# A change to a kernel

A Trainium2 kernel in raw Bass. Each change is traced through the code before it is run; then its result is given, and at the end why.

## The inputs

From the reference program:

~~~python
kernel_name = 'mk_adj_preln_d2_adj_128_8f1b4a'
~~~

The reference program's inputs, by name, type and shape:

~~~text
x: float32 [16, 1024, 128]
adj: float32 [1024, 1024]
L0_gnn_weight: float32 [128, 128]
L0_gnn_bias: float32 [128]
L1_gnn_w3_w: float32 [128, 256]
L1_gnn_w3_b: float32 [128]
L1_gnn_u3_w: float32 [128, 128]
L1_gnn_u3_b: float32 [128]
L1_gnn_w4_w: float32 [128, 256]
L1_gnn_w4_b: float32 [128]
L1_gnn_w5_w: float32 [128, 256]
L1_gnn_w5_b: float32 [128]
L1_gnn_u5_w: float32 [128, 128]
L1_gnn_u5_b: float32 [128]
~~~

## The kernel

This version passes the check below. Lines that stand in the diff are not repeated here, as marked.

~~~python
import concourse.bass as bass
from concourse import mybir
from contextlib import ExitStack
def gnn_kernel(nc, x, adj, w0, b0, w3, b3, u3, c3, w4, b4, w5, b5, u5, c5, out):
    F32 = mybir.dt.float32
    F32R = mybir.dt.float32r
    I32 = mybir.dt.int32
    ACT = mybir.ActivationFunctionType
    ALU = mybir.AluOpType
    BATCHES, NODES, D = x.shape
    P = 128
    BLOCKS = NODES // P
    HALF = NODES // 2
    HB = BLOCKS // 2
    PAIRS = BATCHES // 2
    STEPS = 5
    HRS = 2 + 2 * STEPS
    LAST = HRS - 1
    QS = 2 * STEPS
    EPS = 1e-5
# ... lines 21 to 27 stand in the diff
    ctx = ExitStack()
    with ctx:
        def sb(name, shape, dt=F32):
            return ctx.enter_context(nc.sbuf_tensor(name, shape, dt))
        def two(name, shape, dt=F32):
            return [sb(f"{name}_{s}", shape, dt) for s in range(2)]
        def bank(name):
            return ctx.enter_context(nc.psum_tensor(name, [P, HALF], F32))
        def sem(name):
# ... lines 37 to 46 stand in the diff
        BZ, BR, BV, B0 = range(4)
        bias_in = sb("bias_in", [P, 6])
        bias = sb("bias", [P, 4])
        x_in = two("x_in", [P, BLOCKS, D])
        x1 = two("x1", [P, BLOCKS, D])
        y = two("y", [P, BLOCKS, D])
        nh_hi = two("nh_hi", [P, BLOCKS, D], F32R)
        nh_lo = two("nh_lo", [P, BLOCKS, D], F32R)
        h = two("h", [P, NODES])
        h_hi = two("h_hi", [P, NODES], F32R)
        h_lo = two("h_lo", [P, NODES], F32R)
        z = two("z", [P, NODES])
        stats = two("stats", [P, BLOCKS, 6])
        mean2 = two("mean2", [P, BLOCKS])
        gap = two("gap", [P, BLOCKS])
        rstd = two("rstd", [P, BLOCKS])
        var_eps = two("var_eps", [P, BLOCKS])
        newton = two("newton", [P, BLOCKS])
        shift = two("shift", [P, BLOCKS])
        m_hi = sb("m_hi", [P, NODES], F32R)
        m_lo = sb("m_lo", [P, NODES], F32R)
        hu = sb("hu", [P, NODES])
        rh = sb("rh", [P, NODES])
# ... lines 70 to 82 stand in the diff
        w_hi_done = sem("w_hi_done")
        w_lo_done = sem("w_lo_done")
        bias_done = sem("bias_done")
        adjT_done = sem("adjT_done")
        adj_hi_done = sem("adj_hi_done")
        adj_lo_done = sem("adj_lo_done")
# ... lines 89 to 95 stand in the diff
        v_done = sem("v_done")
        l0_done = sem("l0_done")
        yT_done = sem("yT_done")
        m_hi_done = sem("m_hi_done")
        nh_hi_done = sem("nh_hi_done")
        hu_copied = sem("hu_copied")
        r_ready = sem("r_ready")
        z_ready = sem("z_ready")
        rh_hi_done = sem("rh_hi_done")
        cand_ready = sem("cand_ready")
        h_hi_done = sem("h_hi_done")
        l0_ready = sem("l0_ready")
        y0_ready = sem("y0_ready")
        y_copied = sem("y_copied")
        m_lo_done = sem("m_lo_done")
        nh_lo_done = sem("nh_lo_done")
        r_sum = sem("r_sum")
        z_sum = sem("z_sum")
        rh_done = sem("rh_done")
        rh_lo_done = sem("rh_lo_done")
        diff_done = sem("diff_done")
        zdiff_done = sem("zdiff_done")
        h_ready = sem("h_ready")
        h_lo_done = sem("h_lo_done")
        x1_ready = sem("x1_ready")
        out_ready = sem("out_ready")
        stats_done = sem("stats_done")
        halves_done = sem("halves_done")
        gap_done = sem("gap_done")
        var_done = sem("var_done")
        shift_done = sem("shift_done")
        y1_ready = sem("y1_ready")
        rsqrt_op = sem("rsqrt_op")
        def cols(half):
            return slice(half * HALF, (half + 1) * HALF)
        def blks(half):
            return slice(half * HB, (half + 1) * HB)
# ... lines 133 to 157 stand in the diff
        @block.sync
        def _(sp):
            def load_x(p, slot):
                sp.dma_start(x_in[slot][:, :, :].rearrange("p b d -> p (b d)"),
                             x_dram[bass.ds(2 * p + slot, 1), :, :].rearrange("n p f -> p (n f)")
                             ).then_inc(x_loaded[slot], 16)
            def store(p, slot):
# ... lines 165 to 177 stand in the diff
                for slot in range(2):
                    sp.wait_ge(x1_ready, 2 * (2 * p + slot + 1))
                    load_x(p + 1, slot)
                for slot in range(2):
                    store(p, slot)
            for slot in range(2):
                store(PAIRS - 1, slot)
            for slot in range(2):
                sp.wait_ge(stored[slot], 16 * (PAIRS + 1))
        @block.gpsimd
        def _(pool):
            pool.memset(ident[:, :], 0.0).then_inc(ident_done, 1)
            pool.wait_ge(ident_done, 1)
            pool.affine_select(out=ident[:, :], in_=ident[:, :], compare_op=ALU.not_equal, fill=1.0, base=0,
                               pattern=[[-1, P]], channel_multiplier=1).then_inc(ident_done, 1)
# ... lines 193 to 216 stand in the diff
                        pe.wait_ge(nh_hi_done, 2 * g + k // HB + 1)
                        pe.wait_ge(nh_lo_done, 2 * g + k // HB + 1)
                    for n, (a, b) in enumerate(((nh_hi, adj_hi), (nh_hi, adj_lo), (nh_lo, adj_hi))):
                        last = nc.tensor.matmul(ps_m[half][:, :], a[slot][:, k, :], b[:, k, cols(half)],
                                                start=(k == 0 and n == 0), stop=(k == BLOCKS - 1 and n == 2))
                if blocks[-1] == BLOCKS - 1:
                    last.then_inc(big_done, 1)
            def product(bank_out, w, a_hi, a_lo, half, start=True, stop=True):
                c = cols(half)
# ... lines 226 to 238 stand in the diff
                pe.wait_ge(y1_ready, n + 1)
                for half in range(2):
                    for k in range(HB):
                        last = nc.tensor.transpose(ps_v[half][:, k * P:(k + 1) * P],
                                                   y[slot][:, half * HB + k, :], ident[:, :])
                    last.then_inc(yT_done, 1)
            def finish_candidate(q):
                for half in range(2):
                    pe.wait_ge(rh_hi_done, 2 * q + half + 1)
                    pe.wait_ge(rh_lo_done, 2 * q + half + 1)
# ... lines 249 to 262 stand in the diff
                    transpose_h(other, ps_v)
# ... lines 264 to 269 stand in the diff
                    transpose_h(other, ps_v)
                big(slot, g, 1, range(HB, BLOCKS))
# ... lines 272 to 296 stand in the diff
                for half in range(2):
                    product(ps_u[half], UZR, h_hi[slot], h_lo[slot], half).then_inc(hu_done, 1)
                    pe.wait_ge(m_hi_done, 2 * g + half + 1)
                    pe.wait_ge(m_lo_done, 2 * g + half + 1)
# ... lines 301 to 307 stand in the diff
                if j == 2:
                    pe.wait_ge(y_copied, 2 * n_l0(p, 2))
                elif pending == "step":
                    pe.wait_ge(nh_hi_done, 2 * (g + 2))
                    pe.wait_ge(nh_lo_done, 2 * (g + 2))
                for half in range(2):
                    product(ps_v[half], WV, m_hi, m_lo, half, stop=False)
# ... lines 315 to 343 stand in the diff
                for b in range(HB):
                    last = nc.scalar.activation(y[slot][:, b, :], source[:, b, :], ACT.Identity,
                                                bias=shift[slot][:, b:b + 1], scale=rstd[slot][:, b:b + 1])
                last.then_inc(y0_ready, 1)
                for half, ready in enumerate((y0_ready, y1_ready)):
# ... lines 349 to 354 stand in the diff
            def candidate(q):
                for half in range(2):
# ... lines 357 to 376 stand in the diff
                    normalise(p, 0, 1)
                elif j in (1, 2):
                    normalise(p, 1, other)
                elif not final:
                    normalise(p + 1, 0, 0)
                round_m(g, 1)
                if j in (1, 2):
                    for half in range(2):
# ... lines 385 to 400 stand in the diff
                for half in range(2):
                    act.wait_ge(hu_done, 2 * q + half + 1)
                    nc.scalar.activation(hu[:, cols(half)], ps_u[half][:, :], ACT.Copy).then_inc(hu_copied, 1)
                for half in range(2):
                    c = cols(half)
                    act.wait_ge(r_sum, 2 * q + half + 1)
                    nc.scalar.activation(rh[:, c], rh[:, c], ACT.Sigmoid, bias=bias[:, BR:BR + 1]
                                         ).then_inc(r_ready, 1)
                for half in range(2):
                    c = cols(half)
                    act.wait_ge(rh_done, 2 * q + half + 1)
                    nc.scalar.activation(rh_hi[:, c], rh[:, c], ACT.Copy).then_inc(rh_hi_done, 1)
# ... lines 413 to 443 stand in the diff
                for b in range(BLOCKS):
                    last = nc.vector.bn_stats(stats[slot][:, b, :], source[slot][:, b, :])
                last.then_inc(stats_done, 1)
                dve.wait_ge(stats_done, n + 1)
                st = stats[slot]
                nc.vector.tensor_add(mean2[slot][:, :], st[:, :, 1], st[:, :, 4])
                nc.vector.tensor_sub(gap[slot][:, :], st[:, :, 1], st[:, :, 4])
                nc.vector.tensor_add(var_eps[slot][:, :], st[:, :, 2], st[:, :, 5]).then_inc(halves_done, 1)
                dve.wait_ge(halves_done, n + 1)
                nc.vector.scalar_tensor_tensor(out=gap[slot][:, :], in0=gap[slot][:, :], scalar=0.25,
                                               in1=gap[slot][:, :], op0=ALU.mult, op1=ALU.mult
                                               ).then_inc(gap_done, 1)
                dve.wait_ge(gap_done, n + 1)
                nc.vector.scalar_tensor_tensor(out=var_eps[slot][:, :], in0=var_eps[slot][:, :], scalar=1.0 / D,
                                               in1=gap[slot][:, :], op0=ALU.mult, op1=ALU.add
                                               ).then_inc(var_done, 1)
                dve.wait_ge(var_done, n + 1)
                v, t, r = var_eps[slot], newton[slot], rstd[slot]
                c = RSQRT_OPS * n
                nc.vector.tensor_scalar(v[:, :], v[:, :], EPS, None, ALU.add).then_inc(rsqrt_op, 1)
                dve.wait_ge(rsqrt_op, c + 1)
                nc.vector.tensor_scalar(r[:, :].bitcast(I32), v[:, :].bitcast(I32), -0.5, RSQRT_GUESS,
                                        ALU.mult, ALU.add).then_inc(rsqrt_op, 1)
                for k in range(NEWTON_STEPS):
                    dve.wait_ge(rsqrt_op, c + 3 * k + 2)
                    nc.vector.tensor_mul(t[:, :], r[:, :], r[:, :]).then_inc(rsqrt_op, 1)
                    dve.wait_ge(rsqrt_op, c + 3 * k + 3)
                    nc.vector.scalar_tensor_tensor(out=t[:, :], in0=t[:, :], scalar=-0.5, in1=v[:, :],
                                                   op0=ALU.mult, op1=ALU.mult).then_inc(rsqrt_op, 1)
                    dve.wait_ge(rsqrt_op, c + 3 * k + 4)
                    nc.vector.scalar_tensor_tensor(out=r[:, :], in0=t[:, :], scalar=1.5, in1=r[:, :],
                                                   op0=ALU.add, op1=ALU.mult).then_inc(rsqrt_op, 1)
                dve.wait_ge(rsqrt_op, c + RSQRT_OPS)
                nc.vector.scalar_tensor_tensor(out=shift[slot][:, :], in0=mean2[slot][:, :], scalar=-0.5,
                                               in1=rstd[slot][:, :], op0=ALU.mult, op1=ALU.mult
                                               ).then_inc(shift_done, 1)
                dve.wait_ge(shift_done, n + 1)
                for b in range(HB, BLOCKS):
                    last = nc.vector.tensor_scalar(y[slot][:, b, :], source[slot][:, b, :], r[:, b:b + 1],
                                                   shift[slot][:, b:b + 1], ALU.mult, ALU.add)
                last.then_inc(y1_ready, 1)
            def split_y(g, slot):
                for half in range(2):
                    dve.wait_ge(nh_hi_done, 2 * g + half + 1)
                    nc.vector.scalar_tensor_tensor(out=flat(nh_lo[slot], half), in0=flat(y[slot], half),
                                                   scalar=0.0, in1=flat(nh_hi[slot], half).bitcast(F32),
                                                   op0=ALU.max, op1=ALU.subtract).then_inc(nh_lo_done, 1)
            def rest_m(g, half):
# ... lines 492 to 503 stand in the diff
                    nc.vector.tensor_mul(cand[:, c], cand[:, c], z[slot][:, c]).then_inc(zdiff_done, 1)
                for half in range(2):
# ... lines 506 to 537 stand in the diff
                    for half in range(2):
# ... lines 539 to 553 stand in the diff
                    c = cols(half)
                    dve.wait_ge(hu_copied, 2 * q + half + 1)
# ... lines 556 to 562 stand in the diff
                    nc.vector.tensor_mul(rh[:, c], rh[:, c], h[slot][:, c]).then_inc(rh_done, 1)
                for half in range(2):
                    c = cols(half)
                    dve.wait_ge(rh_hi_done, 2 * q + half + 1)
                    nc.vector.tensor_sub(rh_lo[:, c], rh[:, c], rh_hi[:, c].bitcast(F32)).then_inc(rh_lo_done, 1)
                dve.wait_ge(z_done, 2 * (q + 1))
                for half in range(2):
# ... lines 570 to 581 stand in the diff
    import numpy as _np
    import concourse.bacc as _bacc
    from concourse import mybir as _mybir
    from concourse.bass_utils import run_bass_kernel_spmd as _run
    nc = _bacc.Bacc("TRN2", target_bir_lowering=False, num_devices=1)
    arrays, args = {}, []
    for name in _INS:
        a = _np.ascontiguousarray(inputs[name])
        arrays[f"in_{name}_dram"] = a
        args.append(nc.dram_tensor(f"in_{name}_dram", a.shape, _mybir.dt.from_np(a.dtype), kind="ExternalInput").ap())
    shape = inputs["x"].shape
    args.append(nc.dram_tensor("out_0_dram", shape, _mybir.dt.float32, kind="ExternalOutput").ap())
    gnn_kernel(nc, *args)
    r = _run(nc, [arrays], core_ids=[0])
    return r.results[0]["out_0_dram"]
~~~

## The check

Each version is built for the chip and then run in the instruction-level simulator with its race detector on. The run must end, and the outputs must be finite and agree with the reference within bounds. A version can fail by a data race, a semaphore race, a deadlock, NaN or inf, wrong values, a read of memory that it has not written, or a refusal by the build. The simulator fills memory that was never written with NaN and refuses most reads of bytes that still belong to an earlier tile.

## Change 1, to the kernel above

~~~diff
--- before.py
+++ after.py
@@ -21,7 +21,6 @@
     NEWTON_STEPS = 3
     RSQRT_OPS = 2 + 3 * NEWTON_STEPS
     RSQRT_GUESS = float(0x5F3759DF)
-    RING = 4
     x_dram = x.rearrange("n (p b) d -> n p (b d)", b=BLOCKS)
     out_dram = out.rearrange("n (p b) d -> n p (b d)", b=BLOCKS)
     adj_dram = adj.rearrange("(p b) m -> b p m", b=BLOCKS)
@@ -37,10 +36,9 @@
             return ctx.enter_context(nc.semaphore(name))
         adj_hi = sb("adj_hi", [P, BLOCKS, NODES], F32R)
         adj_lo = sb("adj_lo", [P, BLOCKS, NODES], F32R)
-        adj_in = sb("adj_in", [P, RING, NODES])
+        adj_in = sb("adj_in", [P, BLOCKS, NODES])
         ident = sb("ident", [P, P])
         L0, WZ, WR, WV, UZR, UV = range(6)
-        w_in = sb("w_in", [P, 8, D])
         w_raw = sb("w_raw", [P, 6, D])
         w_hi = sb("w_hi", [P, 6, D], F32R)
         w_lo = sb("w_lo", [P, 6, D], F32R)
@@ -70,13 +68,14 @@
         rh_hi = sb("rh_hi", [P, NODES], F32R)
         rh_lo = sb("rh_lo", [P, NODES], F32R)
         cand = sb("cand", [P, NODES])
+        w_in = cand[:, 0:6 * D].rearrange("p (k d) -> p k d", d=D)
         ps_m = [bank("ps_m0"), bank("ps_m1")]
         ps_v = [bank("ps_v0"), bank("ps_v1")]
         ps_u = [bank("ps_u0"), bank("ps_u1")]
         ps_r = [bank("ps_r0"), bank("ps_r1")]
-        ps_adj = ps_r + ps_v
+        ps_adj = ps_r + ps_v + ps_u
         weights_in = sem("weights_in")
-        adj_in_done = [sem(f"adj_in_done{k}") for k in range(RING)]
+        adj_in_done = [sem(f"adj_in_done{k}") for k in range(BLOCKS)]
         ident_done = sem("ident_done")
         w_sum = sem("w_sum")
         wT_done = sem("wT_done")
@@ -89,7 +88,9 @@
         x_loaded = [sem(f"x_loaded{s}") for s in range(2)]
         stored = [sem(f"stored{s}") for s in range(2)]
         big_done = sem("big_done")
-        h_done = sem("hT_done")
+        h_done = sem("h_done")
+        h0_end_done = sem("h0_end_done")
+        h1_end_done = sem("h1_end_done")
         hu_done = sem("hu_done")
         r_done = sem("r_done")
         z_done = sem("z_done")
@@ -133,25 +134,34 @@
         def flat(t, half):
             return t[:, blks(half), :].rearrange("p b d -> p (b d)")
         def pair_schedule(eng, half_round):
-            def rest_of_pair(p):
-                for j in (1, 2, 3):
-                    half_round(p, j, 0)
+            def layer0(p):
+                half_round(p, 0, 0)
+                half_round(p, 1, 0)
+            def layer1(p):
+                half_round(p, 2, 0)
+                half_round(p, 3, 0)
                 with eng.Fori(0, STEPS - 2) as i:
                     half_round(p, 4, i)
                     half_round(p, 5, i)
                 half_round(p, LAST - 1, 0)
                 half_round(p, LAST, 0)
-            half_round(0, 0, 0)
+            layer0(0)
             with eng.Fori(0, PAIRS - 1) as p:
-                rest_of_pair(p)
-                half_round(p + 1, 0, 0)
-            rest_of_pair(PAIRS - 1)
+                layer1(p)
+                layer0(p + 1)
+            layer1(PAIRS - 1)
+        def before_all(p):
+            return type(p) is int and p == 0
+        def after_all(p):
+            return type(p) is int and p == PAIRS - 1
         def n_all(p, j, i):
             return HRS * p + (j + 2 * i)
         def n_steps(p, j, i):
             return QS * p + (max(j - 2, 0) + 2 * i)
         def n_l0(p, j):
             return 2 * p + min(j, 2)
+        def n_turned(p, j, i):
+            return (HRS - 2) * p + (j - 1 + 2 * i)
         def n_norms(p, layer, slot):
             return 4 * p + 2 * layer + slot
         block = ctx.enter_context(nc.Block())
@@ -165,13 +175,17 @@
                 sp.wait_ge(out_ready, 2 * (2 * p + slot + 1))
                 sp.dma_start(out_dram[bass.ds(2 * p + slot, 1), :, :].rearrange("n p f -> p (n f)"),
                              x1[slot][:, :, :].rearrange("p b d -> p (b d)")).then_inc(stored[slot], 16)
+            load_x(0, 0)
             for b in range(BLOCKS):
-                if b >= RING:
-                    sp.wait_ge(adjT_done, 2 * (b - RING + 1))
-                sp.dma_start(adj_in[:, b % RING, :], adj_dram[b, :, :]).then_inc(adj_in_done[b % RING], 16)
-                if b == RING - 1:
-                    load_x(0, 0)
-                    load_x(0, 1)
+                sp.dma_start(adj_in[:, b, :], adj_dram[b, :, :]).then_inc(adj_in_done[b], 16)
+            load_x(0, 1)
+            for n, w in enumerate((w3, w4, w5)):
+                sp.dma_start(w_in[:, 2 * n:2 * n + 2, :], w.rearrange("o (a c) -> o a c", a=2)
+                             ).then_inc(weights_in, 16)
+            for k, w in ((UZR, u3), (UV, u5), (L0, w0)):
+                sp.dma_start(w_raw[:, k, :], w).then_inc(weights_in, 16)
+            for n, v in enumerate((b3, c3, b4, b5, c5, b0)):
+                sp.dma_start(bias_in[:, n:n + 1], v.rearrange("(d a) -> d a", a=1)).then_inc(weights_in, 16)
             for slot in range(2):
                 sp.sem_inc(stored[slot], 16)
             with sp.Fori(0, PAIRS - 1) as p:
@@ -193,24 +207,28 @@
         @block.tensor
         def _(pe):
             pe.wait_ge(ident_done, 2)
-            for b in range(BLOCKS):
-                pe.wait_ge(adj_in_done[b % RING], 16 * (b // RING + 1))
-                source = adj_in[:, b % RING, :].rearrange("p (q k) -> p k q", k=BLOCKS)
-                for half in range(2):
-                    if b >= 2:
-                        pe.wait_ge(adj_hi_done, 2 * (b - 2) + half + 1)
-                        pe.wait_ge(adj_lo_done, 2 * (b - 2) + half + 1)
+            def transpose_adj(b):
+                pe.wait_ge(adj_in_done[b], 16)
+                source = adj_in[:, b, :].rearrange("p (q k) -> p k q", k=BLOCKS)
+                for half in range(2):
+                    if b >= 3:
+                        pe.wait_ge(adj_hi_done, 2 * (b - 3) + half + 1)
+                        pe.wait_ge(adj_lo_done, 2 * (b - 3) + half + 1)
                     for k in range(HB):
-                        last = nc.tensor.transpose(ps_adj[2 * (b % 2) + half][:, k * P:(k + 1) * P],
+                        last = nc.tensor.transpose(ps_adj[2 * (b % 3) + half][:, k * P:(k + 1) * P],
                                                    source[:, half * HB + k, :], ident[:, :])
                     last.then_inc(adjT_done, 1)
-            pe.wait_ge(w_sum, 1)
-            for k in range(1, 6):
-                last = nc.tensor.transpose(ps_u[k // 5][:, (k - 1) % 4 * D:((k - 1) % 4 + 1) * D],
-                                           w_raw[:, k, :], ident[:, :])
-            last.then_inc(wT_done, 1)
-            pe.wait_ge(adj_hi_done, 2 * BLOCKS)
-            pe.wait_ge(adj_lo_done, 2 * BLOCKS)
+            def transpose_weights():
+                pe.wait_ge(w_sum, 1)
+                pe.wait_ge(adj_lo_done, 2 * BLOCKS)
+                for k in range(1, 6):
+                    last = nc.tensor.transpose(ps_u[k // 5][:, (k - 1) % 4 * D:((k - 1) % 4 + 1) * D],
+                                               w_raw[:, k, :], ident[:, :])
+                last.then_inc(wT_done, 1)
+            for b in range(BLOCKS - 2):
+                transpose_adj(b)
+            pe.wait_ge(adj_hi_done, BLOCKS)
+            pe.wait_ge(adj_lo_done, BLOCKS)
             def big(slot, g, half, blocks):
                 for k in blocks:
                     if half == 0 and k % HB == 0:
@@ -226,13 +244,13 @@
                 nc.tensor.matmul(bank_out[:, :], w_hi[:, w, :], a_hi[:, c], start=start, stop=False)
                 nc.tensor.matmul(bank_out[:, :], w_hi[:, w, :], a_lo[:, c], start=False, stop=False)
                 return nc.tensor.matmul(bank_out[:, :], w_lo[:, w, :], a_hi[:, c], start=False, stop=stop)
-            def transpose_h(slot, banks):
+            def transpose_h(slot, banks, done=h_done):
                 for half in range(2):
                     for k in range(HB):
                         c = (half * HB + k) * P
                         last = nc.tensor.transpose(banks[half][:, k * P:(k + 1) * P], h[slot][:, c:c + P],
                                                    ident[:, :])
-                    last.then_inc(h_done, 1)
+                    last.then_inc(done, 1)
             def transpose_y(p, slot):
                 n = n_norms(p, 1, slot)
                 pe.wait_ge(y0_ready, n + 1)
@@ -249,14 +267,16 @@
                     product(ps_v[half], UV, rh_hi, rh_lo, half, start=False).then_inc(v_done, 1)
             def half_round(p, j, i):
                 slot, g, q = j % 2, n_all(p, j, i), n_steps(p, j, i)
-                first = type(p) is int and p == 0 and j == 0
+                first = before_all(p) and j == 0
                 other = 1 - slot
                 pending = "none" if first else "layer 0" if j in (1, 2) else "last step" if j in (0, LAST) else "step"
                 cut = 2 if pending == "layer 0" else HB
                 if pending == "last step" and j == 0:
                     pe.wait_ge(out_ready, 4 * p - 2)
                 big(slot, g, 0, range(cut))
-                if pending == "layer 0":
+                if first:
+                    transpose_adj(BLOCKS - 2)
+                elif pending == "layer 0":
                     pe.wait_ge(l0_ready, 2 * n_l0(p, j))
                     if j == 2:
                         pe.wait_ge(y_copied, 2 * n_l0(p, 1))
@@ -264,6 +284,10 @@
                 elif pending != "none":
                     finish_candidate(q - 1)
                 big(slot, g, 0, range(cut, BLOCKS))
+                if first:
+                    transpose_adj(BLOCKS - 1)
+                    transpose_weights()
+                    pe.wait_ge(adj_hi_done, 2 * BLOCKS)
                 big(slot, g, 1, range(HB))
                 if pending == "step":
                     pe.wait_ge(h_ready, 2 * q)
@@ -272,25 +296,27 @@
                 if pending == "layer 0":
                     transpose_y(p, other)
                 if j < 2:
-                    if pending == "last step":
-                        pe.wait_ge(h_ready, 2 * q)
-                        transpose_h(other, ps_v)
                     if j == 1:
                         pe.wait_ge(l0_ready, 2 * n_l0(p, 1))
-                    elif not first:
+                    elif first:
+                        pe.wait_ge(w_hi_done, 2)
+                        pe.wait_ge(w_lo_done, 2)
+                    else:
                         pe.wait_ge(z_sum, q)
+                    if j == 1 and not before_all(p):
+                        pe.wait_ge(h_ready, 2 * q)
                         pe.wait_ge(r_sum, 2 * q)
+                        transpose_h(slot, ps_r, h1_end_done)
                     for half in range(2):
                         pe.wait_ge(m_hi_done, 2 * g + half + 1)
                         pe.wait_ge(m_lo_done, 2 * g + half + 1)
                         product(ps_u[half], L0, m_hi, m_lo, half).then_inc(l0_done, 1)
-                    if pending == "last step":
-                        pe.wait_ge(out_ready, 4 * p)
                     return
                 pe.wait_ge(h_hi_done, q + 1)
                 pe.wait_ge(h_lo_done, q + 1)
                 if j == 2:
                     pe.wait_ge(l0_ready, 2 * n_l0(p, 2))
+                    pe.wait_ge(stored[1], 16 * (p + 1))
                 else:
                     pe.wait_ge(z_sum, q)
                     pe.wait_ge(r_sum, 2 * q)
@@ -301,7 +327,7 @@
                     product(ps_r[half], WR, m_hi, m_lo, half).then_inc(r_done, 1)
                 if pending == "last step":
                     pe.wait_ge(h_ready, 2 * q)
-                    transpose_h(other, ps_m)
+                    transpose_h(other, ps_m, h0_end_done)
                 for half in range(2):
                     pe.wait_ge(hu_copied, 2 * q + half + 1)
                     product(ps_u[half], WZ, m_hi, m_lo, half).then_inc(z_done, 1)
@@ -315,29 +341,23 @@
             pair_schedule(pe, half_round)
             finish_candidate(QS * PAIRS - 1)
             pe.wait_ge(h_ready, 2 * QS * PAIRS)
-            transpose_h(1, ps_v)
+            transpose_h(1, ps_v, h1_end_done)
         @block.scalar
         def _(act):
-            for n, w in enumerate((w3, w4, w5)):
-                act.dma_start(w_in[:, 2 * n:2 * n + 2, :], w.rearrange("o (a c) -> o a c", a=2)
-                              ).then_inc(weights_in, 16)
-            act.dma_start(w_raw[:, UZR, :], u3).then_inc(weights_in, 16)
-            act.dma_start(w_raw[:, UV, :], u5).then_inc(weights_in, 16)
-            act.dma_start(w_raw[:, L0, :], w0).then_inc(weights_in, 16)
-            for n, v in enumerate((b3, c3, b4, b5, c5, b0)):
-                act.dma_start(bias_in[:, n:n + 1], v.rearrange("(d a) -> d a", a=1)).then_inc(weights_in, 16)
-            for b in range(BLOCKS):
+            nc.scalar.preload_act_table(ACT.Sigmoid)
+            def round_adj(b):
                 for half in range(2):
                     act.wait_ge(adjT_done, 2 * b + half + 1)
                     nc.scalar.activation(adj_hi[:, blks(half), b * P:(b + 1) * P],
-                                         ps_adj[2 * (b % 2) + half][:, :].rearrange("p (k q) -> p k q", q=P),
+                                         ps_adj[2 * (b % 3) + half][:, :].rearrange("p (k q) -> p k q", q=P),
                                          ACT.Copy).then_inc(adj_hi_done, 1)
-            act.wait_ge(weights_in, 12 * 16)
-            nc.scalar.activation(w_hi[:, L0, :], w_raw[:, L0, :], ACT.Copy).then_inc(w_hi_done, 1)
-            act.wait_ge(wT_done, 1)
-            nc.scalar.activation(w_hi[:, 1:5, :].rearrange("p k d -> p (k d)"), ps_u[0][:, :], ACT.Copy)
-            nc.scalar.activation(w_hi[:, 5, :], ps_u[1][:, 0:D], ACT.Copy).then_inc(w_hi_done, 1)
-            act.wait_ge(bias_done, 1)
+            def round_weights():
+                act.wait_ge(weights_in, 12 * 16)
+                nc.scalar.activation(w_hi[:, L0, :], w_raw[:, L0, :], ACT.Copy).then_inc(w_hi_done, 1)
+                act.wait_ge(wT_done, 1)
+                nc.scalar.activation(w_hi[:, 1:5, :].rearrange("p k d -> p (k d)"), ps_u[0][:, :], ACT.Copy)
+                nc.scalar.activation(w_hi[:, 5, :], ps_u[1][:, 0:D], ACT.Copy).then_inc(w_hi_done, 1)
+                act.wait_ge(bias_done, 1)
             def normalise(p, layer, slot):
                 source, n = (x_in, x1)[layer][slot], n_norms(p, layer, slot)
                 act.wait_ge(shift_done, n + 1)
@@ -349,6 +369,10 @@
                     act.wait_ge(ready, n + 1)
                     nc.scalar.activation(flat(nh_hi[slot], half), flat(y[slot], half), ACT.Relu
                                          ).then_inc(nh_hi_done, 1)
+            def round_first_h(p, j):
+                act.wait_ge(y_copied, 2 * n_l0(p, j))
+                nc.scalar.activation(h_hi[j - 1][:, :], h[j - 1][:, :], ACT.Copy
+                                     ).then_inc(h_hi_done, 1)
             def round_m(g, half):
                 act.wait_ge(big_done, 2 * g + half + 1)
                 nc.scalar.activation(m_hi[:, cols(half)], ps_m[half][:, :], ACT.Copy).then_inc(m_hi_done, 1)
@@ -357,20 +381,25 @@
                     act.wait_ge(v_done, 2 * q + half + 1)
                     nc.scalar.activation(cand[:, cols(half)], ps_v[half][:, :], ACT.Tanh,
                                          bias=bias[:, BV:BV + 1]).then_inc(cand_ready, 1)
+            round_adj(0)
             normalise(0, 0, 0)
+            for b in range(1, BLOCKS - 1):
+                round_adj(b)
             def half_round(p, j, i):
                 slot, g, q = j % 2, n_all(p, j, i), n_steps(p, j, i)
-                first = type(p) is int and p == 0 and j == 0
-                final = type(p) is int and p == PAIRS - 1
+                first, final = before_all(p) and j == 0, after_all(p)
                 other = 1 - slot
                 if j > 2 or (j == 0 and not first):
                     candidate(q - 1)
                 round_m(g, 0)
+                if first:
+                    round_adj(BLOCKS - 1)
+                    round_weights()
                 if 3 <= j < LAST:
                     act.wait_ge(h_ready, 2 * q)
                     nc.scalar.activation(h_hi[other][:, :], h[other][:, :], ACT.Copy).then_inc(h_hi_done, 1)
                     for half in range(2):
-                        act.wait_ge(h_done, 2 * (g - 1) + half + 1)
+                        act.wait_ge(h_done, 2 * n_turned(p, j, i) + half + 1)
                         nc.scalar.activation(flat(nh_hi[other], half), ps_v[half][:, :], ACT.Copy
                                              ).then_inc(nh_hi_done, 1)
                 elif j == 0:
@@ -385,16 +414,16 @@
                         act.wait_ge(yT_done, 2 * n_l0(p, other) + half + 1)
                         nc.scalar.activation(h[other][:, cols(half)], ps_v[half][:, :], ACT.Relu
                                              ).then_inc(y_copied, 1)
-                    act.wait_ge(y_copied, 2 * n_l0(p, j))
-                    nc.scalar.activation(h_hi[other][:, :], h[other][:, :], ACT.Copy).then_inc(h_hi_done, 1)
                 if j < 2:
                     for half in range(2):
                         act.wait_ge(l0_done, 2 * n_l0(p, j) + half + 1)
                         nc.scalar.activation(h[slot][:, cols(half)], ps_u[half][:, :], ACT.Identity,
                                              bias=bias[:, B0:B0 + 1]).then_inc(l0_ready, 1)
-                    if j == 0 and not first:
-                        act.wait_ge(z_sum, q)
-                        act.wait_ge(h_ready, 2 * q)
+                    if j == 1:
+                        round_first_h(p, j)
+                        if not before_all(p):
+                            act.wait_ge(z_sum, q)
+                            act.wait_ge(h_ready, 2 * q)
                     return
                 if j > 2:
                     act.wait_ge(z_sum, q)
@@ -413,31 +442,35 @@
                 act.wait_ge(z_sum, q + 1)
                 nc.scalar.activation(z[slot][:, :], z[slot][:, :], ACT.Sigmoid, bias=bias[:, BZ:BZ + 1]
                                      ).then_inc(z_ready, 1)
+                if j == 2:
+                    round_first_h(p, j)
             pair_schedule(act, half_round)
             candidate(QS * PAIRS - 1)
         @block.vector
         def _(dve):
-            dve.wait_ge(weights_in, 12 * 16)
-            nc.vector.tensor_add(w_raw[:, WZ:WV + 1, :], w_in[:, 0:6:2, :], w_in[:, 1:6:2, :]
-                                 ).then_inc(w_sum, 1)
-            nc.vector.tensor_add(bias[:, BZ:BZ + 1], bias_in[:, 0:1], bias_in[:, 1:2])
-            nc.vector.tensor_add(bias[:, BR:BR + 1], bias_in[:, 2:3], bias_in[:, 1:2])
-            nc.vector.tensor_add(bias[:, BV:BV + 1], bias_in[:, 3:4], bias_in[:, 4:5])
-            nc.vector.tensor_copy(bias[:, B0:B0 + 1], bias_in[:, 5:6]).then_inc(bias_done, 1)
-            for b in range(BLOCKS):
+            def rest_adj(b):
                 for half in range(2):
                     dve.wait_ge(adj_hi_done, 2 * b + half + 1)
                     part = (slice(None), blks(half), slice(b * P, (b + 1) * P))
-                    nc.vector.tensor_sub(adj_lo[part], ps_adj[2 * (b % 2) + half][:, :].rearrange("p (k q) -> p k q", q=P),
-                                         adj_hi[part].bitcast(F32)).then_inc(adj_lo_done, 1)
-            dve.wait_ge(w_hi_done, 1)
-            nc.vector.tensor_sub(w_lo[:, L0, :], w_raw[:, L0, :], w_hi[:, L0, :].bitcast(F32)
-                                 ).then_inc(w_lo_done, 1)
-            dve.wait_ge(w_hi_done, 2)
-            nc.vector.tensor_sub(w_lo[:, 1:5, :].rearrange("p k d -> p (k d)"), ps_u[0][:, :],
-                                 w_hi[:, 1:5, :].rearrange("p k d -> p (k d)").bitcast(F32))
-            nc.vector.tensor_sub(w_lo[:, 5, :], ps_u[1][:, 0:D], w_hi[:, 5, :].bitcast(F32)
-                                 ).then_inc(w_lo_done, 1)
+                    nc.vector.tensor_sub(adj_lo[part], ps_adj[2 * (b % 3) + half][:, :].rearrange(
+                        "p (k q) -> p k q", q=P), adj_hi[part].bitcast(F32)).then_inc(adj_lo_done, 1)
+            def sum_weights():
+                dve.wait_ge(weights_in, 12 * 16)
+                nc.vector.tensor_add(w_raw[:, WZ:WV + 1, :], w_in[:, 0:6:2, :], w_in[:, 1:6:2, :]
+                                     ).then_inc(w_sum, 1)
+                nc.vector.tensor_add(bias[:, BZ:BZ + 1], bias_in[:, 0:1], bias_in[:, 1:2])
+                nc.vector.tensor_add(bias[:, BR:BR + 1], bias_in[:, 2:3], bias_in[:, 1:2])
+                nc.vector.tensor_add(bias[:, BV:BV + 1], bias_in[:, 3:4], bias_in[:, 4:5])
+                nc.vector.tensor_copy(bias[:, B0:B0 + 1], bias_in[:, 5:6]).then_inc(bias_done, 1)
+            def rest_weights():
+                dve.wait_ge(w_hi_done, 1)
+                nc.vector.tensor_sub(w_lo[:, L0, :], w_raw[:, L0, :], w_hi[:, L0, :].bitcast(F32)
+                                     ).then_inc(w_lo_done, 1)
+                dve.wait_ge(w_hi_done, 2)
+                nc.vector.tensor_sub(w_lo[:, 1:5, :].rearrange("p k d -> p (k d)"), ps_u[0][:, :],
+                                     w_hi[:, 1:5, :].rearrange("p k d -> p (k d)").bitcast(F32))
+                nc.vector.tensor_sub(w_lo[:, 5, :], ps_u[1][:, 0:D], w_hi[:, 5, :].bitcast(F32)
+                                     ).then_inc(w_lo_done, 1)
             def layernorm(p, layer, slot):
                 n = n_norms(p, layer, slot)
                 source = x_in if layer == 0 else x1
@@ -492,12 +525,13 @@
                 dve.wait_ge(m_hi_done, 2 * g + half + 1)
                 nc.vector.tensor_sub(m_lo[:, cols(half)], ps_m[half][:, :], m_hi[:, cols(half)].bitcast(F32)
                                      ).then_inc(m_lo_done, 1)
-            def new_state(slot, q):
-                dve.wait_ge(z_ready, q + 1)
+            def new_state_begin(slot, q):
                 for half in range(2):
                     c = cols(half)
                     dve.wait_ge(cand_ready, 2 * q + half + 1)
                     nc.vector.tensor_sub(cand[:, c], cand[:, c], h[slot][:, c]).then_inc(diff_done, 1)
+            def new_state_end(slot, q):
+                dve.wait_ge(z_ready, q + 1)
                 for half in range(2):
                     c = cols(half)
                     dve.wait_ge(diff_done, 2 * q + half + 1)
@@ -506,32 +540,57 @@
                     c = cols(half)
                     dve.wait_ge(zdiff_done, 2 * q + half + 1)
                     nc.vector.tensor_add(h[slot][:, c], h[slot][:, c], cand[:, c]).then_inc(h_ready, 1)
-            def output(slot, g, banks):
-                for half in range(2):
-                    dve.wait_ge(h_done, 2 * g + half + 1)
+            def rest_first_h(p, j):
+                dve.wait_ge(h_hi_done, QS * p + j)
+                nc.vector.tensor_sub(h_lo[j - 1][:, :], h[j - 1][:, :], h_hi[j - 1][:, :].bitcast(F32)
+                                     ).then_inc(h_lo_done, 1)
+            def output(p, slot, banks):
+                for half in range(2):
+                    dve.wait_ge((h0_end_done, h1_end_done)[slot], 2 * p + half + 1)
                     nc.vector.tensor_add(flat(x1[slot], half), flat(x1[slot], half), banks[half][:, :]
                                          ).then_inc(out_ready, 1)
-            for slot in range(2):
-                dve.wait_ge(x_loaded[slot], 16)
-                layernorm(0, 0, slot)
+            dve.wait_ge(x_loaded[0], 16)
+            layernorm(0, 0, 0)
+            for b in range(HB):
+                rest_adj(b)
             split_y(0, 0)
+            sum_weights()
+            for b in range(HB, BLOCKS - 1):
+                rest_adj(b)
             def half_round(p, j, i):
                 slot, g, q = j % 2, n_all(p, j, i), n_steps(p, j, i)
                 other = 1 - slot
-                first = type(p) is int and p == 0 and j == 0
-                final = type(p) is int and p == PAIRS - 1
+                first, final = before_all(p) and j == 0, after_all(p)
                 if j in (1, 2):
+                    if j == 1 and not before_all(p):
+                        new_state_end(1, q - 1)
                     dve.wait_ge(stored[other], 16 * (p + 1))
                     for half in range(2):
-                        dve.wait_ge(h_done, 2 * (g - 1) + half + 1)
+                        dve.wait_ge(h_done, 2 * n_turned(p, j, i) + half + 1)
                         nc.vector.tensor_add(flat(x1[other], half), flat(x_in[other], half), ps_v[half][:, :]
                                              ).then_inc(x1_ready, 1)
                     dve.wait_ge(x1_ready, 2 * n_l0(p, j))
                     layernorm(p, 1, other)
-                elif not first:
-                    new_state(other, q - 1)
-                rest_m(g, 0)
-                if 3 <= j < LAST:
+                    rest_m(g, 0)
+                    split_y(g + 1, other)
+                    rest_m(g, 1)
+                elif first:
+                    rest_m(g, 0)
+                    rest_adj(BLOCKS - 1)
+                    rest_weights()
+                    rest_m(g, 1)
+                    dve.wait_ge(x_loaded[1], 16)
+                    layernorm(0, 0, 1)
+                    split_y(g + 1, 1)
+                elif j == 0:
+                    rest_m(g, 0)
+                    new_state_begin(1, q - 1)
+                    split_y(g + 1, 1)
+                    rest_m(g, 1)
+                elif j < LAST:
+                    new_state_begin(other, q - 1)
+                    new_state_end(other, q - 1)
+                    rest_m(g, 0)
                     dve.wait_ge(h_hi_done, q + 2)
                     nc.vector.tensor_sub(h_lo[other][:, :], h[other][:, :], h_hi[other][:, :].bitcast(F32)
                                          ).then_inc(h_lo_done, 1)
@@ -539,15 +598,18 @@
                         dve.wait_ge(nh_hi_done, 2 * (g + 1) + half + 1)
                         nc.vector.tensor_sub(flat(nh_lo[other], half), ps_v[half][:, :],
                                              flat(nh_hi[other], half).bitcast(F32)).then_inc(nh_lo_done, 1)
-                elif not (final and j == LAST):
-                    split_y(g + 1, other)
-                rest_m(g, 1)
-                if j in (1, 2):
-                    dve.wait_ge(h_hi_done, q + j)
-                    nc.vector.tensor_sub(h_lo[other][:, :], h[other][:, :], h_hi[other][:, :].bitcast(F32)
-                                         ).then_inc(h_lo_done, 1)
-                if j == 0 and not first:
-                    output(1, g - 1, ps_v)
+                    rest_m(g, 1)
+                else:
+                    rest_m(g, 0)
+                    new_state_begin(other, q - 1)
+                    new_state_end(other, q - 1)
+                    rest_m(g, 1)
+                    if not final:
+                        split_y(g + 1, other)
+                if j == 1:
+                    if not before_all(p):
+                        output(p - 1, 1, ps_r)
+                    rest_first_h(p, j)
                 if j < 2:
                     return
                 for half in range(2):
@@ -556,7 +618,7 @@
                     dve.wait_ge(r_done, 2 * q + half + 1)
                     nc.vector.tensor_add(rh[:, c], ps_r[half][:, :], hu[:, c]).then_inc(r_sum, 1)
                 if j == LAST:
-                    output(0, g - 1, ps_m)
+                    output(p, 0, ps_m)
                 for half in range(2):
                     c = cols(half)
                     dve.wait_ge(r_ready, 2 * q + half + 1)
@@ -570,12 +632,15 @@
                     c = cols(half)
                     last = nc.vector.tensor_add(z[slot][:, c], ps_u[half][:, :], hu[:, c])
                 last.then_inc(z_sum, 1)
+                if j == 2:
+                    rest_first_h(p, j)
                 if j in (LAST - 1, LAST) and not final:
                     dve.wait_ge(x_loaded[slot], 16 * (p + 2))
                     layernorm(p + 1, 0, slot)
             pair_schedule(dve, half_round)
-            new_state(1, QS * PAIRS - 1)
-            output(1, HRS * PAIRS - 1, ps_v)
+            new_state_begin(1, QS * PAIRS - 1)
+            new_state_end(1, QS * PAIRS - 1)
+            output(PAIRS - 1, 1, ps_v)
 _INS = ["x", "adj", "L0_gnn_weight", "L0_gnn_bias", "L1_gnn_w3_w", "L1_gnn_w3_b", "L1_gnn_u3_w", "L1_gnn_u3_b",
         "L1_gnn_w4_w", "L1_gnn_w4_b", "L1_gnn_w5_w", "L1_gnn_w5_b", "L1_gnn_u5_w", "L1_gnn_u5_b"]
 def kernel(**inputs):
~~~

### Trace

1. Hunks in order.
 - `RING` goes. `adj_in` grows to `BLOCKS` slots, and `w_in` becomes a view of `cand[:, 0:6*D]`.
 - `ps_adj` gains `ps_u`, making six banks. `adj_in_done` becomes one semaphore per block.
 - `h_done` is split into `h_done`, `h0_end_done` and `h1_end_done`.
 - `pair_schedule` is split into `layer0`/`layer1`. `before_all`, `after_all` and `n_turned` are new.
 - SP: all weight loads move here, and `load_x(0, 1)` follows the adjacency.
 - PE: adjacency blocks 6 and 7 and the weight transposes move into the first half round. The slot 1 end transpose moves to j=1, into `ps_r`. A `stored[1]` wait comes in at j=2.
 - ACT: `round_adj`, `round_weights` and `round_first_h` are new, with a table preload.
 - DVE: `new_state` is split in two, `output` gets new arguments, and the j=0 and first-round order is rewritten.

2. Does SBUF still fit? The bank holds 512 fp32, so with `HALF` = 512, NODES = 1024, BLOCKS = 8 and D = 128:
 - three adjacency tensors, 3·32768 = 98304
 - `ident`, 512
 - three weight tensors, 9216
 - biases, 40
 - nine pairs of [P,1024], 73728
 - `stats`, 384
 - six small pairs, 384
 - seven [P,1024], 28672

 The sum is 211240 bytes against about 208 KiB. The about 1,600 bytes left cover rounding of the small tensors.

3. Can `cand` be overwritten while it holds weights? The only reader is the `w_sum` add. The first write of `cand` is ACT's `candidate(0)` at j=3, behind `v_done`, products with `w_hi`, `wT_done` and `w_sum`. The slices `0:6:2` and `1:6:2` give three rows each of six, matching `WZ:WV + 1`.

4. Adjacency banks. Block b uses pair b%3: 0,3,6 in `ps_r`; 1,4,7 in `ps_v`; 2,5 in `ps_u`. For b=3 the waits are `adj_hi_done` and `adj_lo_done` at 1 and 2, the readers of block 0. For b=7 they are 9 and 10, the readers of block 4. The weight transposes into `ps_u` sit behind `pe.wait_ge(adj_lo_done, 2 * BLOCKS)`, so block 5's readers are through. No overlap appears.

5. Counts of the split semaphores. `h_done` is now raised only at j=1..LAST-1, ten rounds per pair. `n_turned` gives j=1→0, j=2→1, j=3→2, j=4,i=0→3, j=5,i=2→8, LAST-1→9, and the next pair starts at 10. `h0_end_done` rises by 2 per pair at LAST and `h1_end_done` by 2 at j=1 of p≥1, plus the tail. `output` waits `2 * p + half + 1`, which matches both.

6. Can DVE read `ps_r` for the slot 1 output while PE writes `ps_r` at j=2? `pe.wait_ge(stored[1], 16 * (p + 1))` is met, for p≥1, by the store of pair p-1 slot 1. That store waited `out_ready` 4p, both halves of `output(p - 1, 1, ps_r)`. For p=0 the `sem_inc` supplies 16. This is ordered.

7. Start-up up to the first half round, by hand.
 - PE transposes blocks 0..5. ACT does `round_adj(0)`, `normalise(0, 0, 0)`, then blocks 1..6.
 - DVE does `layernorm(0, 0, 0)`, raising `shift_done` to 1, then `rest_adj` 0..3, `split_y(0, 0)`, `sum_weights` and blocks 4..6.
 - ACT's `round_adj(6)` needs `adjT_done` 13 and 14. PE raises them in `transpose_adj(BLOCKS - 2)`, after `big(slot, g, 0, range(4))`.
 - That `big` needs `adj_hi_done` and `adj_lo_done` 8 and the first-half nh counts, all reachable. Column half 0 of adjacency is exactly blocks 0..3.

8. First half round, g=0. PE ends `big` half 0 (`big_done` 1) and transposes block 7 and the weights. ACT does `round_m(0, 0)` (`m_hi_done` 1), `round_adj(7)` and `round_weights()`. DVE does `rest_m(0, 0)`, `rest_adj(7)` and `rest_weights()`. `wT_done`, `w_hi_done` 2 and `w_lo_done` 2 follow, and `bias_done` was raised earlier. PE then finishes `big` half 1, `big_done` 2.

9. What does ACT do next? The branch `elif j == 0:` runs `normalise(p, 0, 1)`, and only after the chain comes `round_m(g, 1)`; those lines are unchanged. `normalise(0, 0, 1)` has n = 1 and begins with `act.wait_ge(shift_done, n + 1)`, so it waits for 2.

10. Who raises `shift_done` to 2? Each `layernorm` adds one, at its last small operation. The removed DVE prologue ran `for slot in range(2): ... layernorm(0, 0, slot)`, giving 2 before any half round. Now the second call stands in the `elif first:` branch, in the order `rest_m(g, 0)`, `rest_adj(BLOCKS - 1)`, `rest_weights()`, `rest_m(g, 1)`, `dve.wait_ge(x_loaded[1], 16)`, `layernorm(0, 0, 1)`.

11. Does `rest_m(0, 1)` get past its wait? It begins with `dve.wait_ge(m_hi_done, 2 * g + half + 1)`, value 2. The only increments of `m_hi_done` are in `round_m`: `round_m(0, 0)` gave 1, and `round_m(0, 1)` is behind ACT's wait of step 9. So ACT waits for DVE's `layernorm(0, 0, 1)`, and DVE waits for ACT's `round_m(0, 1)`. Each queue is in order and neither wait has another source. PE also stops, at `m_hi_done` 2 ahead of the half 1 L0 product. The cycle does not depend on timing.

12. Do later rounds share it? At j=0 of p≥1, `layernorm(p, 0, 1)` was run at LAST of the pair before, so `shift_done` is already 4p+2, and DVE's `split_y(g + 1, 1)` stands ahead of `rest_m(g, 1)`. At j=1 and 2 `layernorm` precedes `rest_m(g, 0)`. At LAST DVE's new order `rest_m(g, 1)` then `split_y` needs only `normalise(p + 1, 0, 0)`, whose `shift_done` came at LAST-1. Only the first round is caught.

13. The new-state split: `new_state_begin` at j=0 leaves the difference in `cand` until `new_state_end(1, q - 1)` at j=1. The next `cand` write is at j=3 and the next `z[1]` write is also at j=3, so the bytes survive.

14. Weighing: space, bank reuse and counts close. The ACT/DVE cycle over `shift_done` 2 and `m_hi_done` 2 is certain on every schedule, in the first half round, before any output. No earlier race was found in the start-up. The forecast is a deadlock.

Verdict before the run: it deadlocks (chance of passing: 3 in 100).

### Result

The version deadlocked.

~~~text
DeadlockException: Deadlock detected!
simulate(): machine quiescent with 29 timeline(s) still parked — deadlock:
  core 0 I-2192: parked on SemWait { wait: SyncWait { sync_type: semaphore, id: 159, ant_name: Some("shift_done"), wait_mode: sem_ge_imm, wait_value: Some(2), wait_reg: None }, receive_overhead_ns: 8 }
  core 0 I-301: parked on SemWait { wait: SyncWait { sync_type: semaphore, id: 132, ant_name: Some("m_hi_done"), wait_mode: sem_ge_imm, wait_value: Some(2), wait_reg: None }, receive_overhead_ns: 12 }
  core 0 I-3027: parked on SemWait { wait: SyncWait { sync_type: semaphore, id: 132, ant_name: Some("m_hi_done"), wait_mode: sem_ge_imm, wait_value: Some(2), wait_reg: None }, receive_overhead_ns: 7 }
[cut]
~~~

## Trying a fix

Steps 9 to 11 found it: ACT is parked on `shift_done` 2, DVE and PE on `m_hi_done` 2. The repair can let `layernorm(0, 0, 1)` run before DVE's `rest_m(g, 1)`, after `rest_weights()`, keeping the later start. The message is cut after three waits.

~~~diff
--- before.py
+++ after.py
@@ -579,7 +579,7 @@
                     rest_adj(BLOCKS - 1)
                     rest_weights()
-                    rest_m(g, 1)
                     dve.wait_ge(x_loaded[1], 16)
                     layernorm(0, 0, 1)
+                    rest_m(g, 1)
                     split_y(g + 1, 1)
                 elif j == 0:
~~~

`rest_weights()` needs only ACT work ahead of `normalise(0, 0, 1)`, so `layernorm` can raise `shift_done` and `y1_ready` to 2. ACT then reaches `round_m(0, 1)`, which releases DVE and PE. Every count and the space total stay as they were. The remaining risk is a race or a wrong value in later rounds, which the deadlock would have hidden; reading the reused banks and split semaphores shows none. Chance of passing: 90 in 100.

The patched version passed the check.

The passing run confirms that the deadlock is gone and that no second fault shows in the check; the patched version was not run on a chip. The patch cures the fault and keeps the moved layernorm. DVE's `rest_m(g, 1)`, and so PE's half 1 L0 product, now also stands behind `x_loaded[1]` and the layernorm. Running ACT's `round_m(g, 1)` ahead of `normalise(0, 0, 1)` would be another place to break the cycle; that was not tried.

## Why change 1 failed

The rule comes from the code: engine queues run in order, and each wait needs an increment that is not queued behind it. The earlier passing kernel ran both layernorms in DVE's prologue, so `shift_done` was already 2 before ACT reached `normalise(0, 0, 1)`.

A chip would hang too, because no increment outside the cycle can meet either wait (not run).

The trace in hindsight. The forecast was right, and steps 9 to 11 decided it. Step 11's stop of PE fits the first `m_hi_done` wait. The recount gives the same 211240 bytes, ten `h_done` rounds per pair and 4p+2 for `shift_done`. The parked waits confirm that the build accepted the space of step 2. The later-round findings of steps 5, 6, 12 and 13 lie past the stop; the patched version, which keeps those lines, passed.

To carry over. When start-up work is moved from a prologue into the first round, list for each engine the waits that now precede it, and check that none depends on an increment that another engine issues only after consuming that work.
